# A change to a kernel

A Trainium2 kernel in raw Bass. Each change is traced through the code before it is run; then its result is given, and at the end why.

## The inputs

From the reference program:

~~~python
kernel_name = 'mk_seq_preln_d1_jaxref_r8_0c9815'
~~~

The reference program's inputs, by name, type and shape:

~~~text
L0_attn_x: float32 [1, 2048, 256]
L0_attn_Wq: float32 [256, 256]
L0_attn_Wk: float32 [64, 256]
L0_attn_Wv: float32 [64, 256]
L0_attn_Wp: float32 [256, 256]
L0_ffn_gate_w: float32 [16, 256]
L0_ffn_w_gate_up: float32 [16, 256, 352]
L0_ffn_w_down: float32 [16, 176, 256]
L0_ffn_shared_gate_up: float32 [256, 704]
L0_ffn_shared_down: float32 [352, 256]
~~~

## The kernel

This version passes the check below. Parts that the changes do not touch are left out, as marked.

~~~python
import math
from contextlib import ExitStack
import concourse.bass as bass
from concourse import mybir
F32 = mybir.dt.float32
BF16 = mybir.dt.bfloat16
I32 = mybir.dt.int32
U32 = mybir.dt.uint32
ALU = mybir.AluOpType
ACT = mybir.ActivationFunctionType
AX = mybir.AxisListType
P = 128
T, C = 2048, 256
NT = T // P
HQ, HK, D = 16, 4, 16
GH = HQ // HK
HALF = D // 2
QKV = (HQ + 2 * HK) * D
KC = C // P
NCH, CT, CW = 4, 4, 512
NP_ = 6
KROW = NP_ * D
MROW = 3
SROW = KROW + MROW
VC = 32
NEG = -1.0e30
EPS = 1e-5
SCALE = D ** -0.5
PSLOT = 3
E, I = 16, 176
TOPK = 2
IH = I // 2
SI = 2 * I
SH = (SI + P - 1) // P
SREST = SI - (SH - 1) * P
SLOTS = (TOPK * T + E * (P - 1)) // P
SLOTS += -SLOTS % 4
RING = 4
CHUNKS = [0, 2, 3, 1]
LAST = NCH - 1
TILES = [CT * c + i for c in CHUNKS for i in range(CT)]
EARLY = 8
MIXED_IN = 5
LATE0 = EARLY + SLOTS
UNITS = [(c, g) for c in CHUNKS for g in range(HK)]
def key_blocks(c):
    return CT * (c + 1)
STEPS = [(u, j) for u, (c, g) in enumerate(UNITS) for j in range(key_blocks(c))]
PIECES = [(u, hh, r, k) for u, (c, g) in enumerate(UNITS) for r in range(CT) for hh in range(GH)
          for k in range(c + 1)]
STEPS_TO = [sum(1 for s in STEPS if s[0] <= u) for u in range(len(UNITS))]
PIECES_TO = [sum(1 for a in PIECES if a[0] <= u) for u in range(len(UNITS))]
DIAG = [m for m, (u, j) in enumerate(STEPS) if j >= CT * UNITS[u][0]]
def attention_order():
    AHEAD, TO_SHIFT, APART = 3.0, 1.0, 0.7
    EACH_FILL = 2.0
    order = []
    later = []
# ... lines 59 to 62 left out
    for w in work:
        done_to.append(done_to[-1] + w)
    first = [start[STEPS_TO[u] - key_blocks(c)] for u, (c, g) in enumerate(UNITS)]
    taken = 0
    def take_piece(now):
        nonlocal taken
        order.append(("max", taken))
        taken += 1
        u = PIECES[taken - 1][0]
        if taken == PIECES_TO[u]:
            order.append(("split", u))
            later.append((now + TO_SHIFT, ("shift", u, 0)))
            later.append((now + TO_SHIFT + APART, ("shift", u, 1)))
    def take_maxima(now, ahead, unit):
        nonlocal taken
        left = [(done_to[PIECES_TO[v]] - done_to[taken]) / max(first[v] - AHEAD - now, 1e-3)
                for v in range(unit + 1, len(UNITS)) if PIECES_TO[v] > taken]
        goal = done_to[taken] + max(left, default=0.0) * ahead + carried[0]
        while taken < len(PIECES) and done_to[taken] + work[taken] / 2 < goal and PIECES[taken][0] < unit + DEEP:
            take_piece(now)
        carried[0] = min(goal - done_to[taken], 1.0)
    carried = [0.0]
    def take(u, now):
        order.append(("take", u))
        later.append((now + 1.0, ("turn", u)))
        if u % HK == HK - 1:
            n = u // HK
            for k in range(4):
                later.append((now + 2.0 + k, (("turn_out", "project")[k // 2], n, k % 2)))
            for k, e in enumerate((("stats", n), ("root", n), ("norm", n), ("apply", n), ("turn_x", n, 0),
                                   ("turn_x", n, 1), ("logits", n), ("rank", n))):
                later.append((now + 6.0 + k, e))
    def take_later(upto, must=()):
        for x in sorted(x for x in later if x[0] <= upto or x[1][0:2] == must):
            later.remove(x)
            order.append(x[1])
    now = -100.0
    quota = 0.0
    for c in range(PREP, NCH):
        for f in range(NFILL):
            order.append(("stack", c, f))
            take_later(now)
            quota += EACH_FILL if c > PREP or f else 0.0
            while quota > 0 and taken < PIECES_TO[DEEP - 1]:
                quota -= work[taken]
                take_piece(now)
            now += 0.4
    order.append(("ones",))
    while taken < PIECES_TO[0]:
        take_piece(now)
    take_later(now, ("shift", 0))
    order.append(("score", 0, 0))
    order.append(("score", 0, 1))
    for m, (u, j) in enumerate(STEPS):
        more = m + 1 < len(STEPS)
# ... lines 118 to 141 left out
DEEP = 5
NFILL = (HQ + HK) // 2
PREP = 2
ORDER = attention_order()
USES = [e for e in ORDER + [("tokens",)] if e[0] in ("max", "shift", "turn", "turn_out", "project", "turn_x",
                                                    "logits", "places", "tokens")]
RBANKS = 3
RING_END = USES.index(("turn", len(UNITS) - 1))
BANK = {e: n % RBANKS if n < RING_END else 1 + n % 2 for n, e in enumerate(USES)}
USE = {e: n for n, e in enumerate(USES)}
BEFORE = {e: max([0] + [i + 1 for i in range(n) if BANK[USES[i]] == BANK[e]]) for e, n in USE.items()}
def ring_loop(fori, step):
    def straight(t0, t1):
        for t in range(t0, t1):
            step(t, t % RING, t // RING, lambda d, t=t: t + d < SLOTS)
    loops = (SLOTS - 3) // RING - 1
    straight(0, RING)
    with fori(0, loops) as b:
        for q in range(RING):
            step(RING + q + RING * b, q, 1 + b, lambda d: True)
    straight(RING + RING * loops, SLOTS)
def program(nc, x, wqkv, wp, rope, wgate, wgu, wdn, wsgu, wsdn, out):
    with ExitStack() as ctx:
        def sb(name, shape, dt=F32):
            return ctx.enter_context(nc.sbuf_tensor(name, shape, dt))
        def sem(name):
            return ctx.enter_context(nc.semaphore(name))
        ps = ctx.enter_context(nc.psum_tensor("ps", [P, 8, 512], F32))
        SCB, OB = 3, 7
        x_sb = sb("x_sb", [P, NT, C])
        xn = sb("xn", [P, NT, C])
        wp_sb = sb("wp_sb", [P, KC, C])
# ... lines 174 to 176 left out
        Ks = big[:, HQ * T:].rearrange("p (h t) -> p h t", h=HK)
# ... lines 178 to 182 left out
        at = [0]
        def piece(n):
            at[0] += n
            return early[:, at[0] - n:at[0]]
        xnT = piece(CT * KC * P).rearrange("p (i k t) -> p i k t", i=CT, k=KC)
        wqkv_sb = piece(KC * QKV).rearrange("p (k n) -> p k n", k=KC)
        PARTW = CT * NP_ * D
        Qn = [piece(HQ * PARTW // 2).bitcast(BF16).rearrange("p (h n) -> p h n", h=HQ), Qs[:, :, T - CW:T - CW + PARTW]]
        Kn = [piece(HK * PARTW // 2).bitcast(BF16).rearrange("p (h n) -> p h n", h=HK), Ks[:, :, T - CW:T - CW + PARTW]]
        def part_of(parts, c, i, slots):
            v = parts[c % 2].rearrange("p h (i s d) -> p h i s d", i=CT, s=NP_)
            return v[:, :, i, slots, :]
        xT_all = early[:, 0:NT * C].rearrange("p (i k t) -> p i k t", i=NT, k=KC)
        V = sb("V", [P, NT, HK, VC])
# ... lines 197 to 208 left out
        RQ = CT * (HQ + HK) * D
# ... lines 210 to 221 left out
        OT = sb("OT", [P, CW])
# ... lines 223 to 225 left out
        at[0] = 0
        def ffn(n, size):
            at[0] += n * size
            return scratch[:, at[0] - n * size:at[0]].rearrange("p (n m) -> p n m", n=n)
# ... lines 230 to 235 left out
        YG = 12
# ... lines 237 to 258 left out
        before = sb("before", [P, P], BF16)
# ... lines 260 to 275 left out
        pos_i = sb("pos_i", [P, TOPK, NT], U32)
        slot_f = sb("slot_f", [P, TOPK, NT])
        pos_f = sb("pos_f", [P, TOPK, NT])
        tok_p = sb("tok_p", [P, SLOTS])
        tok_i = sb("tok_i", [P, SLOTS], U32)
        s_cmp = V[:, :, :, :].rearrange("p i g d -> p (i g d)")[0:1, 0:SLOTS * E].rearrange("p (s e) -> p s e", e=E)
        s_exp = sb("s_exp", [1, SLOTS])
        s_exp_i = sb("s_exp_i", [1, SLOTS], I32)
        xd = nc.dram_tensor("xd", (T, C), F32, kind="Internal").ap()
        ys = nc.dram_tensor("ys", (SLOTS * P, C), F32, kind="Internal").ap()
        x_in = [sem(f"x_in{c}") for c in range(NCH)]
        w_in = sem("w_in")
        consts = sem("consts")
        ones_set = sem("ones_set")
        stats_done = sem("stats_done")
        ln_step = sem("ln_step")
        ln_step2 = sem("ln_step2")
        std_done = sem("std_done")
        xn_ready = sem("xn_ready")
        xnT_ps = sem("xnT_ps")
        xnT_ready = sem("xnT_ready")
        qkv_ps = sem("qkv_ps")
        v_ready = sem("v_ready")
        rope_step = sem("rope_step")
        qpart = sem("qpart")
# ... lines 301 to 304 left out
        stack_ps = sem("stack_ps")
        stack_even = sem("stack_even")
        stack_odd = sem("stack_odd")
        neg_ready = sem("neg_ready")
        neg_step = sem("neg_step")
        m3_ready = sem("m3_ready")
        s_ready = sem("s_ready")
        exp_done = sem("exp_done")
# ... lines 313 to 353 left out
        xd_v = xd.rearrange("(i p) c -> p i c", p=P)
        RANKS = 2 * CT + 3
        R = RANKS * NCH
        LOG_P = int(math.log2(P))
        GB, UB, TB, DB, XB = SCB, SCB + 2, 7, 0, 1
        @block.sync
        def _(sp):
            for c in range(NCH):
                sp.dma_start(x_sb[:, CT * c:CT * c + CT, :], x_v[:, CT * c:CT * c + CT, :]).then_inc(x_in[c], 16)
                if c == 0:
                    sp.dma_start(wqkv_sb[:, :, :], wqkv).then_inc(w_in, 16)
                    sp.dma_start(rope_sb[:, :, :, :], rope).then_inc(w_in, 16)
            sp.dma_start(wp_sb[:, :, :], wp).then_inc(w_in, 16)
            sp.dma_start(wgate_sb[:, :, :], wgate).then_inc(ffn_w, 16)
            sp.dma_start(wsgu_sb[:, :, :], wsgu).then_inc(ffn_w, 16)
            sp.dma_start(wsdn_sb[:, 0:SH - 1, :], wsdn[0:(SH - 1) * P, :].rearrange("(k p) n -> p k n", p=P)).then_inc(ffn_w, 16)
            sp.dma_start(wsdn_sb[0:SREST, SH - 1, :], wsdn[(SH - 1) * P:, :]).then_inc(ffn_w, 16)
            sp.wait_ge(s_ready, 2 * len(STEPS))
            sp.dma_start(wgu_sb, wgu).then_inc(expert_w, 16)
            sp.dma_start(wdn_sb, wdn).then_inc(expert_w, 16)
            def slot_out(t, q, turn, live):
                sp.wait_ge(y_taken, EARLY + t + 1)
                sp.dma_start(ys[bass.ds(t * P, P), :], yb[:, q, :]).then_inc(y_out[q], 16)
            ring_loop(sp.Fori, slot_out)
            for i in range(0, NT, 2):
                sp.wait_ge(mixed, TOPK * (i + 2))
                j = TILES[i]
                sp.dma_start(out_v[:, j:j + 2, :], x_sb[:, j:j + 2, :]).then_inc(out_done, 16)
            sp.wait_ge(out_done, 16 * NT // 2)
        @block.gpsimd
        def _(pool):
            pool.memset(identf[:, :], 0.0).then_inc(consts, 1)
            pool.memset(identb[:, :], 0.0).then_inc(consts, 1)
            pool.memset(maskq[:, :], 0.0).then_inc(consts, 1)
            pool.memset(V[:, :, :, D:VC], 0.0).then_inc(consts, 1)
            pool.wait_ge(consts, 4)
            pool.affine_select(out=identf[:, :], in_=identf[:, :], compare_op=ALU.not_equal, fill=1.0, base=0,
                               pattern=[[-1, P]], channel_multiplier=1).then_inc(consts, 1)
            pool.affine_select(out=identb[:, :], in_=identb[:, :], compare_op=ALU.not_equal, fill=1.0, base=0,
                               pattern=[[-1, P]], channel_multiplier=1).then_inc(consts, 1)
            pool.affine_select(out=maskq[:, CW - P:CW], in_=maskq[:, CW - P:CW], compare_op=ALU.is_ge, fill=NEG,
                               base=0, pattern=[[-1, P]], channel_multiplier=1).then_inc(consts, 1)
            pool.memset(V[:, :, :, D:D + 1], 1.0).then_inc(consts, 1)
            pool.iota(iota_e[:, :], pattern=[[1, E]], base=0, channel_multiplier=0,
                      allow_small_or_imprecise_dtypes=True).then_inc(consts, 1)
            pool.iota(iota_s[:, :], pattern=[[1, SLOTS]], base=0, channel_multiplier=0,
                      allow_small_or_imprecise_dtypes=True).then_inc(consts, 1)
            pool.memset(onesb[:, :], 1.0).then_inc(consts, 1)
            pool.iota(iota_p[:, :], pattern=[[1, P]], base=0, channel_multiplier=0,
                      allow_small_or_imprecise_dtypes=True).then_inc(consts, 1)
            pool.iota(own_p[:, :], pattern=[[0, 1]], base=0, channel_multiplier=1,
                      allow_small_or_imprecise_dtypes=True).then_inc(consts, 1)
            pool.iota(tile_p[:, :], pattern=[[P, NT]], base=0, channel_multiplier=0,
                      allow_small_or_imprecise_dtypes=True).then_inc(consts, 1)
            pool.wait_ge(consts, 14)
            pool.affine_select(out=before[:, :], in_=onesb[:, :], compare_op=ALU.is_gt, fill=0.0, base=0,
                               pattern=[[1, P]], channel_multiplier=-1).then_inc(consts, 1)
            pool.memset(hots[:, NT, :], 0.0).then_inc(consts, 1)
            pool.memset(csum[:, :, :], 0.0).then_inc(consts, 1)
            for e in ORDER:
                if e[0] == "split":
                    u, b = e[1], e[1] % DEEP
                    pool.wait_ge(neg_ready, u + 1)
                    if u >= DEEP:
                        pool.wait_ge(ring_ready, 1 + USE["shift", u - DEEP, 1])
                    pool.tensor_copy(M3[:, b, :, :, 0], neg[:, b]).then_inc(neg_step, 1)
                    pool.wait_ge(neg_step, 4 * u + 1)
                    pool.tensor_tensor(nd1[:, b], neg[:, b], M3[:, b, :, :, 0], ALU.subtract).then_inc(neg_step, 1)
                    pool.wait_ge(neg_step, 4 * u + 2)
                    pool.tensor_copy(M3[:, b, :, :, 1], nd1[:, b]).then_inc(neg_step, 1)
                    pool.wait_ge(neg_step, 4 * u + 3)
                    pool.tensor_tensor(nd2[:, b], nd1[:, b], M3[:, b, :, :, 1], ALU.subtract).then_inc(neg_step, 1)
                    pool.wait_ge(neg_step, 4 * u + 4)
                    pool.tensor_copy(M3[:, b, :, :, 2], nd2[:, b]).then_inc(m3_ready, 1)
                elif e[0] == "values" and e[2] == 0 and e[1] in DIAG:
                    m = e[1]
                    u, j = STEPS[m]
                    lo = P * (j - CT * UNITS[u][0])
                    pool.wait_ge(exp_done, 2 * m + 2)
                    pr = probs[:, m % PSLOT, :, lo:lo + P]
                    pool.affine_select(out=pr, in_=pr, compare_op=ALU.is_ge, fill=0.0, base=0,
                                       pattern=[[0, GH], [1, P]], channel_multiplier=-1).then_inc(masked, 1)
            pool.wait_ge(xd_out, 16 * NCH)
            pool.wait_ge(tok_ready, 1)
            for t in range(SLOTS):
                if t >= RING:
                    pool.wait_ge(xt_ready, t - RING + 1)
# ... lines 441 to 453 left out
        def _(act):
            def root(c):
                act.wait_ge(ln_step, c + 1)
                act.activation(std[:, CT * c:CT * c + CT], var[:, CT * c:CT * c + CT], ACT.Sqrt).then_inc(std_done, 1)
            def take_xnT(c):
                for h in range(2):
                    act.wait_ge(xnT_ps, 2 * c + h + 1)
                    if c and h == 0:
                        act.wait_ge(qkv_ps, CT * c)
                    act.activation(xnT[:, 2 * h:2 * h + 2, :, :],
                                   ps[:, h, :].rearrange("p (i k t) -> p i k t", i=2, k=KC), ACT.Copy).then_inc(xnT_ready, 1)
            def values(c):
                act.wait_ge(rope_step, 5 * c + 5)
                if c == 0:
                    act.wait_ge(consts, 8)
                act.activation(V[:, CT * c:CT * c + CT, :, 0:D],
                               ps[:, 2:6, (HQ + HK) * D:QKV].rearrange("p i (g d) -> p i g d", g=HK),
                               ACT.Copy).then_inc(v_ready, 1)
            def first_part(c, i):
                act.wait_ge(rope_step, 5 * c + 5)
                if c >= 2:
                    act.wait_ge(stack_ps, NFILL * (c - 1))
                src = qk[c % 2]
                act.activation(part_of(Qn, c, i, slice(0, 3)), src[:, i, 0:HQ, :].unsqueeze(2).to_broadcast([P, HQ, 3, D]),
                               ACT.Copy).then_inc(qpart, 1)
                act.activation(part_of(Kn, c, i, slice(0, 6, 3)), src[:, i, HQ:, :].unsqueeze(2).to_broadcast([P, HK, 2, D]),
                               ACT.Copy).then_inc(kpart, 1)
                act.activation(part_of(Kn, c, i, slice(5, 6)), src[:, i, HQ:, :].unsqueeze(2), ACT.Copy).then_inc(kpart, 1)
            def second_parts(c):
                act.wait_ge(split_step, 2 * CT * c + CT)
                for i in range(CT):
                    act.activation(part_of(Qn, c, i, slice(3, 5)), res[:, i, 0:HQ, :].unsqueeze(2).to_broadcast([P, HQ, 2, D]),
                                   ACT.Copy).then_inc(qpart, 1)
                    act.activation(part_of(Kn, c, i, slice(1, 6, 3))[:, :, 0:2], res[:, i, HQ:, :].unsqueeze(2).to_broadcast([P, HK, 2, D]),
                                   ACT.Copy).then_inc(kpart, 1)
            def take_stack(c, f):
                act.wait_ge(stack_ps, NFILL * c + f + 1)
                dst = Qs[0:KROW, 2 * f:2 * f + 2] if f < HQ // 2 else Ks[0:KROW, 2 * f - HQ:2 * f - HQ + 2]
                act.activation(dst[:, :, CW * c:CW * c + CW],
                               ps[0:KROW, 7, :].bitcast(BF16).rearrange("p (h t) -> p h t", h=2),
                               ACT.Copy).then_inc(stack_odd, 1)
            root(0)
            take_xnT(0)
# ... lines 497 to 522 left out
            def silu(n, b, w):
                act.wait_ge(gu_ready, n + 1)
                if not isinstance(n, int) or n >= 2:
                    act.wait_ge(h_ready, n - 1)
                act.activation(gate_act[:, b, 0:w], ps[:, GB + b, 0:w], ACT.Silu).then_inc(silu_done, 1)
            def take_hidden(n, b, shared=False):
                act.wait_ge(th_ready, n + 1)
                if not isinstance(n, int) or n >= 2:
                    act.wait_ge(dn_ready, n - 1)
                if shared:
                    full = (SH - 1) * P
                    act.activation(hT[:, b, 0:full], ps[:, TB, 0:full], ACT.Copy).then_inc(ht_full, 1)
                    act.activation(hT[0:SREST, b, full:full + P], ps[0:SREST, TB, full:full + P], ACT.Copy).then_inc(ht_taken, 1)
                else:
                    act.activation(hT[0:IH, b, 0:2 * P], ps[0:IH, TB, 0:2 * P], ACT.Copy).then_inc(ht_taken, 1)
            for e in ORDER:
# ... lines 539 to 544 left out
                elif e[0] == "take":
                    u = e[1]
                    act.wait_ge(pv_done, STEPS_TO[u])
                    if u:
                        act.wait_ge(ring_ready, 1 + USE["turn", u - 1])
                    act.activation(OT[:, :], ps[:, OB, :], ACT.Copy).then_inc(o_copied, 1)
                elif e[0] == "root":
# ... lines 552 to 572 left out
                act.activation(probs[:, m % PSLOT, 2 * h:2 * h + 2, lo:CW],
                               ps[:, SCB + 2 * h:SCB + 2 * h + 2, lo:CW], ACT.Exp, scale=SCALE).then_inc(exp_done, 1)
            for n in range(MIXED_IN, EARLY):
                take_hidden(n, n % 2, True)
                silu(n + 2, n % 2, SI if n + 2 < EARLY else I)
                if n == MIXED_IN:
                    act.wait_ge(route, RANKS * NCH)
                    act.activation(lexp[:, :, :], lsub[:, :, :], ACT.Exp).then_inc(lexp_done, 1)
            def routed(t, q, turn, live):
                take_hidden(EARLY + t, q % 2)
                silu(EARLY + t + 2, q % 2, I if live(2) else SI)
# ... lines 584 to 589 left out
        def _(dve):
            def normalise(c, xsrc):
                t0, t1 = CT * c, CT * c + CT
                s = 7 * c
                dve.wait_ge(x_in[c], 16)
                for i in range(t0, t1):
                    dve.bn_stats(stats[:, i, :], xsrc[:, i, :]).then_inc(stats_done, 1)
                for i in range(t0, t1):
                    dve.wait_ge(stats_done, NT * 0 + 2 * t0 + (i - t0) + 1)
                    dve.bn_aggr(mv[:, i, :], stats[:, i, :]).then_inc(stats_done, 1)
                dve.wait_ge(stats_done, 2 * t1)
                dve.tensor_scalar(var[:, t0:t1], mv[:, t0:t1, 1], EPS, None, ALU.add).then_inc(ln_step, 1)
            def newton(t, root_done, count, step, s):
                dve.wait_ge(root_done, count)
                dve.reciprocal(rstd0[:, t], std[:, t]).then_inc(step, 1)
                dve.wait_ge(step, s + 1)
                dve.tensor_tensor(newt[:, t], rstd0[:, t], rstd0[:, t], ALU.mult).then_inc(step, 1)
                dve.wait_ge(step, s + 2)
                dve.tensor_tensor(newt2[:, t], newt[:, t], var[:, t], ALU.mult).then_inc(step, 1)
                dve.wait_ge(step, s + 3)
                dve.tensor_scalar(newt3[:, t], newt2[:, t], -0.5, 1.5, ALU.mult, ALU.add).then_inc(step, 1)
                dve.wait_ge(step, s + 4)
                dve.tensor_tensor(rstd[:, t], newt3[:, t], rstd0[:, t], ALU.mult).then_inc(step, 1)
            def finish_normalise(c, xsrc):
                t0, t1 = CT * c, CT * c + CT
                newton(slice(t0, t1), std_done, c + 1, ln_step2, 5 * c)
                dve.wait_ge(ln_step2, 5 * c + 5)
                for i in range(t0, t1):
                    dve.tensor_scalar(xn[:, i, :], xsrc[:, i, :], mv[:, i, 0:1], rstd[:, i:i + 1],
                                      ALU.subtract, ALU.mult).then_inc(xn_ready, 1)
            def rotate(c, steps=range(5)):
                s = 5 * c
                dst = qk[c % 2]
                src = ps[:, 2:6, 0:(HQ + HK) * D].rearrange("p i (h d) -> p i h d", d=D)
                shape = [P, CT, HQ + HK, HALF]
                a, b = slice(0, HALF), slice(HALF, D)
                products = ((rc, a, a, 0), (rc, b, b, 0), (dst, a, b, 2), (dst, b, a, 1))
                for n in steps:
                    if n == 0:
                        dve.wait_ge(qkv_ps, CT * c + CT)
                        if c:
                            dve.wait_ge(rope_step, s)
                        if c == 0:
                            dve.wait_ge(w_in, 48)
                        if c >= 2:
                            dve.wait_ge(qpart, 2 * CT * (c - 2) + CT)
                            dve.wait_ge(kpart, 3 * CT * (c - 2) + 2 * CT)
                    if n < 4:
                        to, half, of, row = products[n]
                        dve.tensor_tensor(to[:, :, :, half], src[:, :, :, of], rope_sb[:, CT * c:CT * c + CT, row, :]
                                          .unsqueeze(2).to_broadcast(shape), ALU.mult).then_inc(rope_step, 1)
                    else:
                        dve.wait_ge(rope_step, s + 4)
                        dve.tensor_tensor(dst, rc, dst, ALU.add).then_inc(rope_step, 1)
            def split_first(c, i):
                dve.wait_ge(qpart, 2 * CT * c + i + 1)
                dve.wait_ge(kpart, 3 * CT * c + 2 * i + 2)
                if c:
                    dve.wait_ge(split_step, 2 * CT * c)
                dve.tensor_tensor(res[:, i, 0:HQ, :].unsqueeze(2), qk[c % 2][:, i, 0:HQ, :].unsqueeze(2),
                                  part_of(Qn, c, i, slice(0, 1)), ALU.subtract).then_inc(k_step, 1)
                dve.tensor_tensor(res[:, i, HQ:, :].unsqueeze(2), qk[c % 2][:, i, HQ:, :].unsqueeze(2),
                                  part_of(Kn, c, i, slice(0, 1)), ALU.subtract).then_inc(split_step, 1)
            def split_second(c):
                for i in range(CT):
                    dve.wait_ge(qpart, 2 * CT * c + CT + i + 1)
                    dve.wait_ge(kpart, 3 * CT * c + 2 * CT + i + 1)
                    dve.tensor_tensor(part_of(Qn, c, i, slice(5, 6)), res[:, i, 0:HQ, :].unsqueeze(2),
                                      part_of(Qn, c, i, slice(3, 4)), ALU.subtract).then_inc(k_step, 1)
                    dve.tensor_tensor(part_of(Kn, c, i, slice(2, 3)), res[:, i, HQ:, :].unsqueeze(2),
                                      part_of(Kn, c, i, slice(1, 2)), ALU.subtract).then_inc(split_step, 1)
            def take_stack(c, f):
                dve.wait_ge(stack_ps, NFILL * c + f + 1)
                dst = Qs[0:KROW, 2 * f:2 * f + 2] if f < HQ // 2 else Ks[0:KROW, 2 * f - HQ:2 * f - HQ + 2]
                dve.tensor_copy(dst[:, :, CW * c:CW * c + CW],
                                ps[0:KROW, 6, :].bitcast(BF16).rearrange("p (h t) -> p h t", h=2)).then_inc(stack_even, 1)
            normalise(0, x_sb)
            finish_normalise(0, x_sb)
            for c in range(1, NCH):
                normalise(c, x_sb)
            finish_normalise(1, x_sb)
            dve.memset(Ks[KROW:P, :, 0:T - CW], 1.0).then_inc(ones_set, 1)
            rotate(0)
            finish_normalise(2, x_sb)
            dve.wait_ge(rope_step, 5)
            for i in range(CT):
                split_first(0, i)
            rotate(1)
            split_second(0)
            def stack_step(c, f):
                if f % 2:
                    return
                if c + 1 < NCH and f == 0:
                    dve.wait_ge(rope_step, 5 * (c + 2))
# ... lines 684 to 695 left out
            for c in range(PREP):
                for f in range(NFILL):
                    stack_step(c, f)
            def routes():
                dve.wait_ge(route, RANKS * NCH)
                for k in range(TOPK):
                    dve.tensor_tensor(hot[:, k], iota_e[:, :].unsqueeze(1).to_broadcast([P, NT, E]),
                                      top_f[:, :, k:k + 1].to_broadcast([P, NT, E]), ALU.is_equal).then_inc(route, 1)
                dve.wait_ge(route, R + 2)
                dve.tensor_tensor(hots[:, 0:NT, :], hot[:, 0], hot[:, 1], ALU.add).then_inc(hots_ready, 1)
# ... lines 706 to 741 left out
            def slot_experts():
                dve.tensor_tensor(s_cmp[:, :, :], iota_s[0:1, :].unsqueeze(2).to_broadcast([1, SLOTS, E]),
                                  csum[0:1, 0, 8:].unsqueeze(1).to_broadcast([1, SLOTS, E]), ALU.is_ge).then_inc(places_step, 1)
                dve.wait_ge(places_step, 19)
                dve.tensor_reduce(s_exp[:, :], s_cmp[:, :, :], AX.X, ALU.add).then_inc(places_step, 1)
                dve.wait_ge(places_step, 20)
                dve.tensor_scalar(s_exp_i[:, :], s_exp[:, :], float(E - 1), None, ALU.min).then_inc(slots_ready, 1)
            def slot_onehots():
                dve.tensor_tensor(slot_hot[:, :, :], iota_s[:, :].unsqueeze(1).to_broadcast([P, TOPK * NT, SLOTS]),
                                  slot_f[:, :, :].rearrange("p k i -> p (k i)").unsqueeze(2).to_broadcast([P, TOPK * NT, SLOTS]),
                                  ALU.is_equal).then_inc(onehots, 1)
                dve.wait_ge(onehots, 1)
                dve.tensor_scalar(slot_val[:, :, 0:SLOTS], slot_hot[:, :, :], own_p[:, 0:1], None, ALU.mult).then_inc(onehots, 1)
                for k in range(TOPK):
                    dve.tensor_tensor(slot_val[:, k * NT:(k + 1) * NT, SLOTS:], slot_hot[:, k * NT:(k + 1) * NT, :],
                                      tile_p[:, :].unsqueeze(2).to_broadcast([P, NT, SLOTS]), ALU.mult).then_inc(onehots, 1)
            def pos_onehots():
                for n in range(TOPK * NT):
                    k, i = n // NT, n % NT
                    dve.tensor_scalar(pos_hot[:, n, :], iota_p[:, :], pos_f[:, k, i:i + 1], None,
                                      ALU.is_equal).then_inc(onehots, 1)
            def tokens():
                bank = ps[:, BANK["tokens",], :]
                dve.wait_ge(ring_ready, USE["tokens",] + 1)
                dve.tensor_copy(tok_p[:, :], bank[:, 0:SLOTS]).then_inc(places_step, 1)
                dve.wait_ge(places_step, 21)
                dve.tensor_tensor(tok_i[:, :], tok_p[:, :], bank[:, SLOTS:2 * SLOTS], ALU.add).then_inc(tok_ready, 1)
                dve.wait_ge(tok_ready, 1)
                dve.nop().then_inc(ring_used, 1)
            def weights():
                dve.wait_ge(lexp_done, 1)
                dve.tensor_reduce(lsum[:, :], lexp[:, :, 0:E], AX.X, ALU.add).then_inc(places_step, 1)
                dve.wait_ge(places_step, 22)
                dve.reciprocal(wtok[:, 0, :], lsum[:, :]).then_inc(places_step, 1)
                dve.wait_ge(places_step, 23)
                dve.tensor_tensor(wtok[:, 1, :], wtok[:, 0, :], lexp[:, :, E], ALU.mult).then_inc(places_step, 1)
            def gate(n, b, up):
                w = up.shape[1]
                dve.wait_ge(silu_done, n + 1)
                if not isinstance(n, int) or n >= 2:
                    dve.wait_ge(th_ready, n - 1)
                dve.tensor_tensor(hidden[:, b, 0:w], gate_act[:, b, 0:w], up, ALU.mult).then_inc(h_ready, 1)
            def shared_gate(n):
                gate(n, n % 2, ps[:, UB + n % 2, 0:SI])
            def routed_gate(n, b):
                gate(n, b, ps[:, GB + b, I:2 * I])
            def take_slot(s, b):
                dve.wait_ge(xt_ready, s + 1)
                if not isinstance(s, int) or s >= 2:
                    dve.wait_ge(gu_ready, EARLY + s - 1)
                dve.tensor_copy(xgT[:, b, :], ps[:, XB + b, 0:KC * P]).then_inc(xt_taken, 1)
            def add_shared(n):
                i = TILES[n] if n < EARLY else TILES[n - SLOTS]
                dve.wait_ge(dn_ready, n + 1)
                dve.tensor_tensor(x_sb[:, i, :], ps[:, DB, 0:C], x_sb[:, i, :], ALU.add).then_inc(y_taken, 1)
            for e in ORDER:
# ... lines 798 to 802 left out
                elif e[0] == "gate":
                    shared_gate(e[1])
                elif e[0] == "down":
                    add_shared(e[1])
                elif e[0] == "routes":
                    routes()
                elif e[0] == "places":
                    places()
                elif e[0] == "slot_onehots":
                    slot_onehots()
                elif e[0] == "pos_onehots":
                    pos_onehots()
                elif e[0] == "ones":
                    dve.wait_ge(stack_odd, NCH * NFILL // 2)
                    dve.wait_ge(stack_even, NCH * NFILL // 2)
                    dve.memset(Ks[KROW:P, :, T - CW:T], 1.0).then_inc(ones_set, 1)
                elif e[0] == "max":
                    n = e[1]
                    u, hh, r, k = PIECES[n]
                    c = UNITS[u][0]
                    w = CW if k < c else P * (r + 1)
                    src = bank[:, 0:w]
                    if k < c:
                        dve.tensor_reduce(part[:, u % DEEP, hh, r, k:k + 1], src, AX.X, ALU.max).then_inc(ring_used, 1)
                    else:
                        if n >= 2:
                            dve.wait_ge(ring_used, USE["max", n - 2] + 1)
                        dve.tensor_tensor_reduce(junk[:, n % 2, 0:w], src, maskq[:, CW - w:CW], 1.0, 3 * NEG, ALU.add,
                                                 ALU.max, part[:, u % DEEP, hh, r, k:k + 1]).then_inc(ring_used, 1)
                elif e[0] == "split":
                    u = e[1]
                    c = UNITS[u][0]
                    dve.wait_ge(ring_used, USE["max", PIECES_TO[u] - 1] + 1)
                    if u >= DEEP:
                        dve.wait_ge(m3_ready, u - DEEP + 1)
                    dve.tensor_reduce(neg[:, u % DEEP], part[:, u % DEEP, :, :, 0:c + 1], AX.X, ALU.max,
                                      negate=True).then_inc(neg_ready, 1)
                elif e[0] == "shift":
                    _, u, h = e
                    c, g = UNITS[u]
                    h0 = GH * g + 2 * h
                    dve.tensor_copy(Qs[KROW:SROW, h0:h0 + 2, CW * c:CW * c + CW],
                                    bank[KROW:SROW, :].bitcast(BF16).rearrange("p (h t) -> p h t", h=2)
                                    ).then_inc(ring_used, 1)
                elif e[0] == "turn":
# ... lines 848 to 850 left out
                    if u:
                        dve.wait_ge(ring_used, USE["turn", u - 1] + 1)
                    dve.reciprocal(rden[:, :, :], o[:, :, :, D]).then_inc(rden_ready, 1)
                    dve.wait_ge(rden_ready, u + 1)
                    if g == 0 and u:
                        dve.wait_ge(ring_ready, 1 + USE["turn_out", u // HK - 1, 1])
                    dve.tensor_tensor(
                        attn[:, :, GH * D * g:GH * D * (g + 1)].rearrange("p i (h d) -> p i h d", h=GH), o[:, :, :, 0:D],
                        rden[:, :, :].unsqueeze(3).to_broadcast([P, CT, GH, D]), ALU.mult).then_inc(ring_used, 1)
                elif e[0] == "turn_out":
                    _, n, h = e
                    if n:
                        dve.wait_ge(ring_ready, 1 + USE["project", n - 1, h])
                    dve.tensor_copy(aT[:, 2 * h:2 * h + 2, :, :], bank.rearrange("p (i k t) -> p i k t", i=2, k=KC)
                                    ).then_inc(ring_used, 1)
# ... lines 866 to 897 left out
                elif e[0] == "logits":
                    c = CHUNKS[e[1]]
                    dve.wait_ge(consts, 17)
                    dve.tensor_copy(lg[:, CT * c:CT * c + CT, :], bank[:, 0:CT * E].rearrange("p (i e) -> p i e", i=CT)
                                    ).then_inc(ring_used, 1)
# ... lines 903 to 919 left out
            for n in range(MIXED_IN, EARLY):
# ... lines 921 to 927 left out
                if n == EARLY - 3:
                    weights()
            def routed(t, q, turn, live):
                n = EARLY + t
                if live(1):
                    routed_gate(n + 1, (q + 1) % 2)
                else:
                    shared_gate(n + 1)
                if live(3):
                    take_slot(t + 3, (q + 3) % 2)
                dve.wait_ge(dn_ready, n + 1)
                if not isinstance(t, int) or t >= RING:
                    dve.wait_ge(y_out[q], 16 * turn)
                dve.tensor_copy(yb[:, q, :], ps[:, DB, 0:C]).then_inc(y_taken, 1)
            ring_loop(dve.Fori, routed)
            def mix(n):
                i, k = TILES[n // TOPK], n % TOPK
                dve.wait_ge(yg_in[n % YG], 16 * (n // YG + 1))
                if k:
                    dve.wait_ge(mixed, n)
                dve.scalar_tensor_tensor(out=x_sb[:, i, :], in0=yg[:, n % YG, :], scalar=wtok[:, k, i:i + 1],
                                         in1=x_sb[:, i, :], op0=ALU.mult, op1=ALU.add).then_inc(mixed, 1)
# ... lines 950 to 957 left out
        def _(pe):
            def turn_x(c):
                for h in range(2):
                    pe.wait_ge(xn_ready, CT * c + 2 * h + 2)
                    if c:
                        pe.wait_ge(xnT_ready, 2 * (c - 1) + h + 1)
                    for i in range(2):
                        for k in range(KC):
                            t = pe.transpose(ps[:, h, (2 * i + k) * P:(2 * i + k + 1) * P],
                                             xn[:, CT * c + 2 * h + i, k * P:(k + 1) * P], identf[:, :])
                    t.then_inc(xnT_ps, 1)
            def project_qkv(c, i):
                if i == 0 and c == 0:
                    pe.wait_ge(w_in, 48)
                elif i == 0:
                    pe.wait_ge(v_ready, c)
                    pe.wait_ge(rope_step, 5 * c)
                pe.wait_ge(xnT_ready, 2 * c + i // 2 + 1)
                for k in range(KC):
                    m = pe.matmul(ps[:, 2 + i, 0:QKV], xnT[:, i, k, :], wqkv_sb[:, k, :],
                                  start=(k == 0), stop=(k == KC - 1))
                m.then_inc(qkv_ps, 1)
            def turn_stack(c, f):
                if f == 0:
                    pe.wait_ge(split_step, 2 * CT * (c + 1))
                    pe.wait_ge(k_step, 2 * CT * (c + 1))
                    pe.wait_ge(qpart, 2 * CT * (c + 1))
                    pe.wait_ge(kpart, 3 * CT * (c + 1))
                n = NFILL * c + f
                if n >= 2:
                    pe.wait_ge((stack_even, stack_odd)[f % 2], n // 2)
                bank = ps[0:KROW, 6 + f % 2, :].bitcast(BF16)
                for h in range(2):
                    for i in range(CT):
                        hh = 2 * f + h
                        src = Qn[c % 2][:, hh, :] if hh < HQ else Kn[c % 2][:, hh - HQ, :]
                        t = pe.transpose(bank[:, (CT * h + i) * P:(CT * h + i + 1) * P],
                                         src[:, i * KROW:(i + 1) * KROW], identb[:, :])
                t.then_inc(stack_ps, 1)
            pe.wait_ge(consts, 8)
            for c in range(2):
                turn_x(c)
                for i in range(CT):
                    project_qkv(c, i)
            def stack_step(c, f):
                if c + 2 < NCH and f == 0:
                    turn_x(c + 2)
                turn_stack(c, f)
                if c + 2 < NCH and 0 < f <= CT:
                    project_qkv(c + 2, f - 1)
# ... lines 1008 to 1010 left out
            def shared_up(n):
                i = TILES[n] if n < EARLY else TILES[n - SLOTS]
                if n >= 2:
                    pe.wait_ge(h_ready, n - 1)
                else:
                    pe.wait_ge(exp_done, 2 * len(STEPS))
                for half in range(2):
                    for k in range(KC):
                        m = pe.matmul(ps[:, (GB, UB)[half] + n % 2, 0:SI], xT_all[:, i, k, :],
                                      wsgu_sb[:, k, half * SI:(half + 1) * SI], start=(k == 0), stop=(k == KC - 1))
                m.then_inc(gu_ready, 1)
            def free_bank(e):
                if BEFORE[e]:
                    pe.wait_ge(ring_used, BEFORE[e])
                return ps[:, BANK[e], :]
            def places():
                bank = free_bank(("places",))
                pe.wait_ge(hots_ready, 1)
                pe.wait_ge(consts, 17)
                pe.matmul(bank[:, 0:(NT + 1) * E], before[:, :], hots[:, :, :].rearrange("p i e -> p (i e)"),
                          start=True, stop=False)
                for i in range(NT):
                    t = pe.matmul(bank[:, (i + 1) * E:(NT + 1) * E].rearrange("p (i e) -> p i e", e=E), onesb[:, :],
                                  hots[:, i:i + 1, :].to_broadcast([P, NT - i, E]), start=False, stop=(i == NT - 1))
                t.then_inc(ring_ready, 1)
            def tokens():
                bank = free_bank(("tokens",))
                pe.wait_ge(onehots, 2 + TOPK + TOPK * NT)
                for n in range(TOPK * NT):
                    t = pe.matmul(bank[:, 0:2 * SLOTS], pos_hot[:, n, :], slot_val[:, n, :],
                                  start=(n == 0), stop=(n == TOPK * NT - 1))
                t.then_inc(ring_ready, 1)
            def turn_hidden(n, b, shared=False):
                pe.wait_ge(h_ready, n + 1)
                if not isinstance(n, int) or n >= 1:
                    pe.wait_ge(ht_taken, n)
                for k in range(SH if shared else 2):
                    lo, hi = (k * P, min((k + 1) * P, SI)) if shared else (k * IH, (k + 1) * IH)
                    t = pe.transpose(ps[0:hi - lo, TB, k * P:(k + 1) * P], hidden[:, b, lo:hi], identf[:, :])
                t.then_inc(th_ready, 1)
            def shared_down(n):
                pe.wait_ge(ht_taken, n + 1)
                if n:
                    pe.wait_ge(y_taken, n)
                pe.wait_ge(ht_full, (n if n < EARLY else n - SLOTS) + 1)
                for k in range(SH):
                    rows = P if k < SH - 1 else SREST
                    m = pe.matmul(ps[:, DB, 0:C], hT[0:rows, n % 2, k * P:(k + 1) * P], wsdn_sb[0:rows, k, :],
                                  start=(k == 0), stop=(k == SH - 1))
                m.then_inc(dn_ready, 1)
            for e in ORDER:
# ... lines 1062 to 1065 left out
                elif e[0] == "max":
# ... lines 1067 to 1075 left out
                    pe.matmul(bank[:, 0:w], Qs[0:KROW, GH * g + hh, t:t + P],
                              Ks[0:KROW, g, CW * k:CW * k + w], start=True, stop=True).then_inc(ring_ready, 1)
                elif e[0] == "shift":
                    _, u, h = e
                    pe.wait_ge(m3_ready, u + 1)
                    rows = bank[KROW:SROW, :].bitcast(BF16)
                    for q in range(2):
# ... lines 1083 to 1086 left out
                elif e[0] == "score":
# ... lines 1088 to 1091 left out
                    if m == 0 and h == 0:
                        pe.wait_ge(ones_set, 2)
                        pe.wait_ge(stack_even, NCH * NFILL // 2)
                        pe.wait_ge(stack_odd, NCH * NFILL // 2)
                    if j == 0 and h == 0:
                        pe.wait_ge(ring_used, USE["shift", u, 1] + 1)
# ... lines 1098 to 1103 left out
                elif e[0] == "values":
# ... lines 1105 to 1119 left out
                    if h == 1:
                        o.then_inc(pv_done, 1)
                elif e[0] == "turn":
                    u = e[1]
                    pe.wait_ge(o_copied, u + 1)
                    for i in range(CT):
                        t = pe.transpose(bank[:, i * P:(i + 1) * P], OT[:, i * P:(i + 1) * P], identf[:, :])
                    t.then_inc(ring_ready, 1)
                elif e[0] == "turn_out":
                    _, n, h = e
                    pe.wait_ge(ring_used, 1 + USE["turn", HK * n + HK - 1])
                    for i in range(2):
                        for k in range(KC):
                            t = pe.transpose(bank[:, (2 * i + k) * P:(2 * i + k + 1) * P],
                                             attn[:, 2 * h + i, k * P:(k + 1) * P], identf[:, :])
                    t.then_inc(ring_ready, 1)
                elif e[0] == "project":
                    _, n, h = e
                    pe.wait_ge(ring_used, 1 + USE["turn_out", n, h])
                    for i in range(2):
                        for k in range(KC):
                            t = pe.matmul(bank[:, i * C:(i + 1) * C], aT[:, 2 * h + i, k, :], wp_sb[:, k, :],
                                          start=(i == 0 and k == 0), stop=(k == KC - 1), skip_group_check=True)
                    t.then_inc(ring_ready, 1)
                elif e[0] == "turn_x":
                    _, n, h = e
                    pe.wait_ge(xn2_ready, CT * n + 2 * h + 2)
                    for i in range(2):
                        for k in range(KC):
                            t = pe.transpose(bank[:, (2 * i + k) * P:(2 * i + k + 1) * P],
                                             xn[:, CT * CHUNKS[n] + 2 * h + i, k * P:(k + 1) * P], identf[:, :])
# ... lines 1151 to 1167 left out
                elif e[0] == "places":
                    places()
            def turn_slot(s, q, turn):
                pe.wait_ge(xg_in[q], 16 * (turn + 1))
                if not isinstance(s, int) or s >= 2:
                    pe.wait_ge(xt_taken, s - 1)
                for k in range(KC):
                    m = pe.transpose(ps[:, XB + q % 2, k * P:(k + 1) * P], xg[:, q, k * P:(k + 1) * P], identf[:, :])
                m.then_inc(xt_ready, 1)
            expert_reg = [pe.alloc_register(f"expert{q}") for q in range(RING)]
            def load_expert(s, q):
                pe.reg_load(expert_reg[q], s_exp_i[0:1, bass.ds(s, 1)])
            def routed_up(s, q, b):
                e = pe.snap(expert_reg[q], min_val=0, max_val=E - 1)
                pe.wait_ge(xt_taken, s + 1)
                pe.wait_ge(h_ready, EARLY + s - 1)
                for k in range(KC):
                    m = pe.matmul(ps[:, GB + b, 0:2 * I], xgT[:, b, k * P:(k + 1) * P],
                                  wgu_sb[:, bass.ds(e, 1), k, :], start=(k == 0), stop=(k == KC - 1))
                m.then_inc(gu_ready, 1)
            tokens()
            for n in range(MIXED_IN, EARLY):
# ... lines 1190 to 1203 left out
                shared_down(n)
            def routed(t, q, turn, live):
                n = EARLY + t
                turn_hidden(n, q % 2)
# ... lines 1208 to 1228 left out
def rope_table():
    import numpy as np
    inv = (1.0 / np.float32(10000.0) ** (np.arange(HALF, dtype=np.float32) / np.float32(HALF))).astype(np.float32)
    ang = (np.arange(T, dtype=np.float32)[:, None] * inv[None, :]).astype(np.float32).astype(np.float64)
    tab = np.stack([np.cos(ang), np.sin(ang), -np.sin(ang)], 1).astype(np.float32)
    return np.ascontiguousarray(tab.reshape(NT, P, 3, HALF).transpose(1, 0, 2, 3))
def layout(inputs):
    import numpy as np
    a = {k: np.asarray(v) for k, v in inputs.items()}
    rows = lambda w: np.ascontiguousarray(w.T.reshape(KC, P, -1).transpose(1, 0, 2))
    wqkv = np.concatenate([a["L0_attn_Wq"], a["L0_attn_Wk"], a["L0_attn_Wv"]], 0)
    return {"x": np.ascontiguousarray(a["L0_attn_x"].reshape(T, C)), "wqkv": rows(wqkv), "wp": rows(a["L0_attn_Wp"]),
            "rope": rope_table(), "wgate": rows(a["L0_ffn_gate_w"]),
            "wgu": np.ascontiguousarray(a["L0_ffn_w_gate_up"].reshape(E, KC, P, 2 * I).transpose(2, 0, 1, 3)),
            "wdn": np.ascontiguousarray(a["L0_ffn_w_down"].reshape(E, 2, IH, C).transpose(2, 0, 1, 3)),
            "wsgu": rows(a["L0_ffn_shared_gate_up"].T),
            "wsdn": np.ascontiguousarray(a["L0_ffn_shared_down"])}
def kernel(**inputs):
    import concourse.bacc as bacc
    from concourse.bass_utils import run_bass_kernel_spmd
    arrays = layout(inputs)
    nc = bacc.Bacc("TRN2", target_bir_lowering=False, num_devices=1)
    args = {k: nc.dram_tensor(k, v.shape, mybir.dt.from_np(v.dtype), kind="ExternalInput").ap() for k, v in arrays.items()}
    out = nc.dram_tensor("out", (T, C), F32, kind="ExternalOutput").ap()
    program(nc, **args, out=out)
    r = run_bass_kernel_spmd(nc, [arrays], core_ids=[0])
    return r.results[0]["out"].reshape(1, T, C)
~~~

## The check

Each version is built for the chip and then run in the instruction-level simulator with its race detector on. The run must end, and the outputs must be finite and agree with the reference within bounds. A version can fail by a data race, a semaphore race, a deadlock, NaN or inf, wrong values, a read of memory that it has not written, or a refusal by the build. The simulator fills memory that was never written with NaN and refuses most reads of bytes that still belong to an earlier tile. The race detector takes semaphore waits and drains, with what follows from them, as order. Queue order serves between TensorE's matmuls and transposes, except in the row-tile case below; on another engine it does not order a compute instruction's write after an earlier compute instruction's read, whatever the distance. It also counts as data races, when nothing orders them, two engines on one PSUM bank and 32-partition quadrant, reads included; two matmuls from different row tiles of one tiling mode into one bank and quadrant; and two Pool instructions in which different Q7 cores both read or both write the same 16 partitions, the cores being counted from each operand's start partition. A wait on an engine's compute instruction covers its earlier compute instructions. Most reads of SBUF or PSUM bytes last written under another tensor's name are refused, padding included.

## Change 1, to the kernel above

~~~diff
--- before.py
+++ after.py
@@ -84,14 +84,14 @@
     carried = [0.0]
     def take(u, now):
         order.append(("take", u))
-        later.append((now + 1.0, ("turn", u)))
+        later.append((now + 2.0, ("turn", u)))
         if u % HK == HK - 1:
             n = u // HK
             for k in range(4):
-                later.append((now + 2.0 + k, (("turn_out", "project")[k // 2], n, k % 2)))
+                later.append((now + 3.0 + k, (("turn_out", "project")[k // 2], n, k % 2)))
             for k, e in enumerate((("stats", n), ("root", n), ("norm", n), ("apply", n), ("turn_x", n, 0),
                                    ("turn_x", n, 1), ("logits", n), ("rank", n))):
-                later.append((now + 6.0 + k, e))
+                later.append((now + 7.0 + k, e))
     def take_later(upto, must=()):
         for x in sorted(x for x in later if x[0] <= upto or x[1][0:2] == must):
             later.remove(x)
@@ -285,6 +285,7 @@
         ys = nc.dram_tensor("ys", (SLOTS * P, C), F32, kind="Internal").ap()
         x_in = [sem(f"x_in{c}") for c in range(NCH)]
         w_in = sem("w_in")
+        wp_in = sem("wp_in")
         consts = sem("consts")
         ones_set = sem("ones_set")
         stats_done = sem("stats_done")
@@ -363,7 +364,7 @@
                 if c == 0:
                     sp.dma_start(wqkv_sb[:, :, :], wqkv).then_inc(w_in, 16)
                     sp.dma_start(rope_sb[:, :, :, :], rope).then_inc(w_in, 16)
-            sp.dma_start(wp_sb[:, :, :], wp).then_inc(w_in, 16)
+            sp.dma_start(wp_sb[:, :, :], wp).then_inc(wp_in, 16)
             sp.dma_start(wgate_sb[:, :, :], wgate).then_inc(ffn_w, 16)
             sp.dma_start(wsgu_sb[:, :, :], wsgu).then_inc(ffn_w, 16)
             sp.dma_start(wsdn_sb[:, 0:SH - 1, :], wsdn[0:(SH - 1) * P, :].rearrange("(k p) n -> p k n", p=P)).then_inc(ffn_w, 16)
@@ -410,8 +411,19 @@
                                pattern=[[1, P]], channel_multiplier=-1).then_inc(consts, 1)
             pool.memset(hots[:, NT, :], 0.0).then_inc(consts, 1)
             pool.memset(csum[:, :, :], 0.0).then_inc(consts, 1)
+            pool.wait_ge(consts, 17)
+            pool.memset(Ks[KROW:P, :, 0:T - CW], 1.0).then_inc(ones_set, 1)
+            pool.wait_ge(ones_set, 1)
+            splits = 0
             for e in ORDER:
-                if e[0] == "split":
+                if e[0] == "ones":
+                    pool.wait_ge(stack_odd, NCH * NFILL // 2)
+                    pool.wait_ge(stack_even, NCH * NFILL // 2)
+                    if splits:
+                        pool.wait_ge(m3_ready, splits)
+                    pool.memset(Ks[KROW:P, :, T - CW:T], 1.0).then_inc(ones_set, 1)
+                    pool.wait_ge(ones_set, 2)
+                elif e[0] == "split":
                     u, b = e[1], e[1] % DEEP
                     pool.wait_ge(neg_ready, u + 1)
                     if u >= DEEP:
@@ -425,6 +437,7 @@
                     pool.tensor_tensor(nd2[:, b], nd1[:, b], M3[:, b, :, :, 1], ALU.subtract).then_inc(neg_step, 1)
                     pool.wait_ge(neg_step, 4 * u + 4)
                     pool.tensor_copy(M3[:, b, :, :, 2], nd2[:, b]).then_inc(m3_ready, 1)
+                    splits += 1
                 elif e[0] == "values" and e[2] == 0 and e[1] in DIAG:
                     m = e[1]
                     u, j = STEPS[m]
@@ -630,7 +643,7 @@
                         if c:
                             dve.wait_ge(rope_step, s)
                         if c == 0:
-                            dve.wait_ge(w_in, 48)
+                            dve.wait_ge(w_in, 32)
                         if c >= 2:
                             dve.wait_ge(qpart, 2 * CT * (c - 2) + CT)
                             dve.wait_ge(kpart, 3 * CT * (c - 2) + 2 * CT)
@@ -668,7 +681,6 @@
             for c in range(1, NCH):
                 normalise(c, x_sb)
             finish_normalise(1, x_sb)
-            dve.memset(Ks[KROW:P, :, 0:T - CW], 1.0).then_inc(ones_set, 1)
             rotate(0)
             finish_normalise(2, x_sb)
             dve.wait_ge(rope_step, 5)
@@ -812,10 +824,6 @@
                     slot_onehots()
                 elif e[0] == "pos_onehots":
                     pos_onehots()
-                elif e[0] == "ones":
-                    dve.wait_ge(stack_odd, NCH * NFILL // 2)
-                    dve.wait_ge(stack_even, NCH * NFILL // 2)
-                    dve.memset(Ks[KROW:P, :, T - CW:T], 1.0).then_inc(ones_set, 1)
                 elif e[0] == "max":
                     n = e[1]
                     u, hh, r, k = PIECES[n]
@@ -968,7 +976,7 @@
                     t.then_inc(xnT_ps, 1)
             def project_qkv(c, i):
                 if i == 0 and c == 0:
-                    pe.wait_ge(w_in, 48)
+                    pe.wait_ge(w_in, 32)
                 elif i == 0:
                     pe.wait_ge(v_ready, c)
                     pe.wait_ge(rope_step, 5 * c)
@@ -1135,6 +1143,7 @@
                     t.then_inc(ring_ready, 1)
                 elif e[0] == "project":
                     _, n, h = e
+                    pe.wait_ge(wp_in, 16)
                     pe.wait_ge(ring_used, 1 + USE["turn_out", n, h])
                     for i in range(2):
                         for k in range(KC):
~~~

### Trace

1. Hunks, in order.
- `take`: "turn", "turn_out"/"project" and the stats…rank chain are all delayed by 1.0. This touches ORDER, USES, BANK, USE and BEFORE.
- New semaphore `wp_in`.
- SP: the `wp_sb` load increments `wp_in` instead of `w_in`.
- Pool: `wait_ge(consts, 17)`, memset of `Ks[96:128, :, 0:1536]`, `ones_set` to 1, wait; a new "ones" branch memsets `Ks[96:128, :, 1536:2048]`.
- Pool: `splits += 1` per "split".
- DVE `rotate`: `w_in` 48 becomes 32.
- DVE: the first Ks memset is removed.
- DVE: the "ones" branch is removed with its waits on `stack_odd` and `stack_even`.
- PE `project_qkv`: `w_in` 48 becomes 32.
- PE "project": new `wait_ge(wp_in, 16)`.

2. `w_in`. Two DMAs now increment it, `wqkv_sb` and `rope_sb`, 16 each. Can 32 be met by a partial landing? No third DMA feeds it, so 32 is the final value and means both landed. The Trainium skill, DMA: Bandwidth & Descriptors, warns of thresholds filled by another DMA's early increments; a wait for the full total avoids that. No printed line still waits for 48, which would now hang.

3. `wp_in`. One DMA, one value, 16. The printed reader of `wp_sb` is the "project" matmul, directly behind `pe.wait_ge(wp_in, 16)`; later trips find 16 again. One extra semaphore is small against the 256 on the core, of which some are reserved.

4. First Pool memset, Pool neighbours. KROW = 6·16 = 96, so 32 partitions from 96, bf16, SBUF: legal for Pool, which lacks PSUM access. The Trainium skill, GPSIMD Engine Reference, states that consecutive Pool instructions are no barrier between Q7 cores. Count of `consts`: 4 memsets, 3 selects (7), V memset (8), iota_e, iota_s, onesb, iota_p, own_p, tile_p (14), `before`, `hots`, `csum` (17). So `wait_ge(consts, 17)` covers every earlier Pool instruction, and `wait_ge(ones_set, 1)` holds every later one.

5. First memset against other engines. Do others touch rows 96..127 of Ks columns 0..1535 early? `take_stack` writes `Ks[0:KROW, …]`, other partitions. `Kn[1]` is `Ks[:, :, 1536:1920]` (PARTW = 4·6·16 = 384), other columns. `Kn[0]` is in `early`. "max" reads `Ks[0:KROW]`. The score matmul is left out; it stands behind `pe.wait_ge(ones_set, 2)` at m = 0, h = 0. The memset writes under the same view `Ks` as before, so the name is unchanged.

6. Second memset. Rows 96..127 of columns 1536..1919 belong to `Kn[1]`, written by ACT and DVE for chunks 1 and 3 and read by PE `turn_stack`. NFILL = 10, NCH·NFILL//2 = 20. Each of `stack_even`, `stack_odd` rises 5 per chunk, so 20 is final. `stack_odd` 20 is ACT `take_stack(3, 9)` behind `stack_ps` ≥ 40, the last transpose of chunk 3. That wait covers earlier PE instructions, and `turn_stack(3, 0)` waited `split_step` 32, `k_step` 32, `qpart` 32, `kpart` 48. All writers and readers of `Kn[1]` therefore precede the memset. DVE `split_second(3)` reads `Kn` slot 1 and is covered by `split_step` 32.

7. Second memset, Pool neighbours. `splits` counts at build time the "split" entries ahead of "ones". Each ends with `then_inc(m3_ready, 1)`, only Pool increments it, so `m3_ready` ≥ splits covers the last copy into M3. With splits = 0 the preceding instruction is the first memset, already waited. `ones_set` goes 1, then 2, both from Pool with a wait between; `wait_ge(ones_set, 2)` holds later splits and selects.

8. Deadlock at Pool "ones"? Pool blocks until stack counts reach 20. All "stack" entries precede "ones" in ORDER. Could a PE or DVE entry ahead of "ones" need a Pool action behind it? PE "shift" u waits `m3_ready` u+1, and "shift" u is queued into `later` only after "split" u is appended, so its split is ahead of "ones" too. Those splits wait `neg_ready` u+1 from DVE at the same position; u < DEEP there, since `taken < PIECES_TO[DEEP - 1]`. Every dependency points backwards in ORDER.

9. Waits lost by DVE: `stack_odd` ≥ 20 and `stack_even` ≥ 20. They gave DVE knowledge of all 40 stack transposes and all ACT copies. Which later DVE access leaned on that? "shift" writes `Qs[96:99, h0:h0+2, 512c:512c+512]`; for c = 3 this overlaps `Qn[1]` (`Qs[:, :, 1536:1920]`), read by `turn_stack(3, f)` for f ≤ 7. UNITS with CHUNKS [0, 2, 3, 1]: c = 3 is u = 8..11. DVE's own `take_stack(3, 8)` executes `dve.wait_ge(stack_ps, 39)` ahead of "ones", covering transposes f = 0..8 and, through f = 0, `qpart` 32. Units 8..11 cannot be split before "ones" (step 8, u < 5), so the shift comes later on DVE and the overlap is ordered. What remains uncovered by that wait is transposes f = 9 (K heads 2, 3) and ACT copies f = 7, 9. Bank 7 and Ks rows 0..95 are not touched by the printed DVE entries of the attention phase. From the first score on, PE holds both counts itself, and DVE waits on PE inherit them.

10. Reordering. USE, BANK, BEFORE are recomputed from ORDER, and PE `free_bank` waits `ring_used` ≥ BEFORE. The chain keeps its spacing: turn +2, turn_out +3, +4, project +5, +6, stats +7 onward. The question is whether "turn" u still precedes "take" u+1, since ACT "take" waits `ring_ready` ≥ 1 + USE["turn", u−1]. Takes are one unit apart: 4 steps for u = 0..3, 12 for c = 2, 16 for c = 3, 8 for c = 1. If `now` advances about one per step, +2.0 lands inside the shortest unit. The lines that advance `now` and call `take` (118 to 141) are left out.

11. Chain against the next chunk. DVE "turn" with g = 0 waits USE["turn_out", n−1, 1], placed 4 after its take while that turn is a full unit plus 2 later; both shifted by the same 1.0, so their relative order holds. "rank" of chunk 0 sits at +14, and the next chain starts 48 steps later. "turn" of u = 15 must stay in ORDER for RING_END; the tail placement of "routes", "places", "gate" and "down" against the last chain is in the left-out lines.

12. Weighing. No printed line shows a fault. The semaphore split closes on full totals. The riskiest new access is the Pool memset over `Kn[1]` bytes at `Ks[96:128, :, 1536:2048]`, closed by `pool.wait_ge(stack_odd, NCH * NFILL // 2)`, with `pool.wait_ge(m3_ready, splits)` closing the Pool-core side. The residual risk is the shifted schedule in unprinted parts of `attention_order`, which could give a race or deadlock in the tail. The forecast is a pass.

Verdict before the run: it passes the check (chance of passing: 80 in 100).

### Result

The version passed the check.

## Why change 1 passed

A near version failed with a data race:

~~~text
RaceCondition: Serialization hazard (Pool instruction with Q7 core 6 writing SBUF partitions 96-111 then Pool instruction with Q7 core 0 writing SBUF partitions 96-111): the earlier instruction is Pool instruction #22 and engine Pool is only synchronized with Pool instructions through #19 when the current instruction issues; two Q7 cores both reading, or both writing, the same 16 SBUF partitions at the same time can corrupt data and hang the Pool engine (seen on trn2 hardware). Make the Pool engine wait for the earlier instruction's completion before it issues the current one.
Earlier instruction:
[cut]
~~~

From that version to this one:

~~~diff
--- before.py
+++ after.py
@@ -412,10 +412,16 @@
             pool.memset(hots[:, NT, :], 0.0).then_inc(consts, 1)
             pool.memset(csum[:, :, :], 0.0).then_inc(consts, 1)
+            pool.wait_ge(consts, 17)
             pool.memset(Ks[KROW:P, :, 0:T - CW], 1.0).then_inc(ones_set, 1)
+            pool.wait_ge(ones_set, 1)
+            splits = 0
             for e in ORDER:
                 if e[0] == "ones":
                     pool.wait_ge(stack_odd, NCH * NFILL // 2)
                     pool.wait_ge(stack_even, NCH * NFILL // 2)
+                    if splits:
+                        pool.wait_ge(m3_ready, splits)
                     pool.memset(Ks[KROW:P, :, T - CW:T], 1.0).then_inc(ones_set, 1)
+                    pool.wait_ge(ones_set, 2)
                 elif e[0] == "split":
                     u, b = e[1], e[1] % DEEP
@@ -432,4 +438,5 @@
                     pool.wait_ge(neg_step, 4 * u + 4)
                     pool.tensor_copy(M3[:, b, :, :, 2], nd2[:, b]).then_inc(m3_ready, 1)
+                    splits += 1
                 elif e[0] == "values" and e[2] == 0 and e[1] in DIAG:
                     m = e[1]
~~~

The weakest place is the pair of `Ks[KROW:P, …]` memsets moved from VectorE to Pool. `KROW` = 6·16 = 96, so their operand starts at partition 96. By the rule stated with the check, Q7 cores are counted from the operand's start partition: core 0 writes partitions 96-111, while in a 128-partition instruction core 6 writes them. Two such Pool instructions without a wait are a race whatever bytes they touch.

The near version had the memsets without waits on the neighbouring Pool instructions, and its message names this pair of cores: "core 6 writing SBUF partitions 96-111 then … core 0". The `Ks` memsets are the only printed Pool operands that start at partition 96. The message has Pool synchronized through #19 and the earlier instruction at #22; those three instructions match the `before` select and the `hots` and `csum` memsets issued after `pool.wait_ge(consts, 14)`, which the first `Ks` memset follows directly. The message, cut, names no tensor.

`pool.wait_ge(consts, 17)` closes it: 17 Pool instructions increment `consts`, so all have completed. `pool.wait_ge(ones_set, 1)` and `pool.wait_ge(ones_set, 2)` hold back the Pool work after each memset, and `pool.wait_ge(m3_ready, splits)` completes the last split before the second; versions lacking only one of these are not run. In the earlier kernel the memsets ran on VectorE, where the Q7 rule does not apply. The message reports the hazard as seen on trn2 hardware; the simulator pass settles nothing about the chip.

The trace in hindsight. Steps 4 and 7 decided it: `consts` recounts to 17, and each memset has a Pool wait before and after. Step 4 cited only the general warning that consecutive Pool instructions are no barrier, without naming cores 0 and 6 on partitions 96-111. The 48 steps of step 11 hold from one chain to the next, since chunk 2 has 4 units of 12 steps; counted from "rank" at +14, the next "turn_out" at +51 is 37 later, if `now` advances one per step. Steps 5, 10 and 11 rested on left-out lines, steps 10 and 11 also on that guess about `now`. The pass settles, for the simulator, their doubt about the delayed schedule and the waits dropped from VectorE in step 9.

To carry over. When an instruction whose operand starts at a non-zero partition is moved onto Pool, map its Q7 cores from that start partition. Then check for a completion wait against both the preceding and the following Pool instruction, even where the tensors differ.
